# Fusing the inverse-standard-deviation arithmetic of the layer norm on GpSimd and dropping two constant columns

A Trainium2 kernel in Tile, reviewed for correctness before it was run.

## The reference

~~~python
import numpy as np
import jax
import jax.numpy as jnp
def _softmax(x, axis=-1):
    return jax.nn.softmax(x, axis=axis)
def _gelu(x):
    return jax.nn.gelu(x, approximate=True)
def _silu(x):
    return jax.nn.silu(x)
def _sigmoid(x):
    return jax.nn.sigmoid(x)
def _layernorm(x, axis=-1, eps=1e-05):
    m = jnp.mean(x, axis=axis, keepdims=True)
    v = jnp.var(x, axis=axis, keepdims=True)
    return (x - m) / jnp.sqrt(v + eps)
def _scatter_add(tgt, idx, src, axis=0):
    return tgt.at[idx].add(src)
def _segment_sum(src, seg, n):
    return jax.ops.segment_sum(src, seg, n)
kernel_name = 'mk_xattn_seq_d1_seqx_r2_da25b8'
def setup_inputs(seed: int=0):
    np.random.seed(seed)
    _w = jnp.asarray
    def _rec_inputs():
        import jax
        import jax.numpy as jnp
        _rk = jax.random.key(seed)
        x = -0.0002928 + 1 * jax.random.normal(jax.random.fold_in(_rk, 1), (4, 2048, 512), jnp.float32)
        _lenS = 2048 - jax.random.randint(jax.random.fold_in(_rk, 7), (4,), 0, max(1, 2048 // 4) + 1, jnp.int32)
        _lenS2 = 77 - jax.random.randint(jax.random.fold_in(_rk, 8), (4,), 0, max(1, 77 // 4) + 1, jnp.int32)
        _ctx_1024P = jax.random.normal(jax.random.fold_in(_rk, 11), (4, 16, 512), jnp.float32)
        _ctx_1024c = jax.random.dirichlet(jax.random.fold_in(_rk, 511), 0.3 * jnp.ones((16,), jnp.float32), (4, 77))
        _ctx_1024t = jnp.einsum('bsk,bkd->bsd', _ctx_1024c, _ctx_1024P)
        _ctx_1024t = _ctx_1024t * jax.lax.rsqrt(jnp.mean(jnp.square(_ctx_1024t)) + 1e-12) * 0.953939
        ctx_1024 = -1.39393e-06 + 0.999914 * (_ctx_1024t + 0.3 * jax.random.normal(jax.random.fold_in(_rk, 611), (4, 77, 512), jnp.float32))
        _validS = jnp.arange(2048)[None, :] < _lenS[:, None]
        _validS2 = jnp.arange(77)[None, :] < _lenS2[:, None]
        _causal = jnp.tril(jnp.ones((2048, 2048), dtype=bool))
        mask_BxSxS2_bk1 = jnp.broadcast_to(_validS2[:, None, :], (4, 2048, 77))
        return (x, ctx_1024, mask_BxSxS2_bk1)
    x, ctx_1024, mask_BxSxS2_bk1 = _rec_inputs()
    def _L0_xattn_setup():
        import jax, jax.numpy as jnp
        import numpy as np
        B, S, D, H = (2, 1024, 512, 16)
        HD = D // H
        EPS = 1e-05
        key = jax.random.key(seed)
        ks = jax.random.split(key, 9)
        q = jax.random.normal(ks[0], (B, S, D), dtype=jnp.float32)
        k = jax.random.normal(ks[1], (B, S, D), dtype=jnp.float32)
        v = jax.random.normal(ks[2], (B, S, D), dtype=jnp.float32)
        sc = 1.0 / np.sqrt(D)
        wq = jax.random.normal(ks[3], (D, D), dtype=jnp.float32) * sc
        wk = jax.random.normal(ks[4], (D, D), dtype=jnp.float32) * sc
        wv = jax.random.normal(ks[5], (D, D), dtype=jnp.float32) * sc
        wo = jax.random.normal(ks[6], (D, D), dtype=jnp.float32) * sc
        gamma = jnp.ones((D,), dtype=jnp.float32)
        beta = jnp.zeros((D,), dtype=jnp.float32)
        causal = ~jnp.tril(jnp.ones((S, S), dtype=bool))
        mask = jnp.broadcast_to(causal, (B, S, S))
        return {'q': q, 'k': k, 'v': v, 'wq': wq, 'wk': wk, 'wv': wv, 'wo': wo, 'gamma': gamma, 'beta': beta, 'mask': mask}
    _L0_xattn_all = _L0_xattn_setup()
    _L0_xattn_in = {k: v for k, v in _L0_xattn_all.items() if k in ('wq', 'wk', 'wv', 'wo', 'gamma', 'beta')}
    del _L0_xattn_all
    return {'x': x, 'ctx_1024': ctx_1024, 'mask_BxSxS2_bk1': mask_BxSxS2_bk1, 'L0_xattn_wq': _L0_xattn_in['wq'], 'L0_xattn_wk': _L0_xattn_in['wk'], 'L0_xattn_wv': _L0_xattn_in['wv'], 'L0_xattn_wo': _L0_xattn_in['wo'], 'L0_xattn_gamma': _L0_xattn_in['gamma'], 'L0_xattn_beta': _L0_xattn_in['beta']}
def reference(x, ctx_1024, mask_BxSxS2_bk1, L0_xattn_wq, L0_xattn_wk, L0_xattn_wv, L0_xattn_wo, L0_xattn_gamma, L0_xattn_beta):
    import jax
    import jax.numpy as jnp
    def _L0_xattn_ref(q, k, v, wq, wk, wv, wo, gamma, beta, mask):
        import jax, jax.numpy as jnp
        import numpy as np
        B, S, D, H = (2, 1024, 512, 16)
        HD = D // H
        EPS = 1e-05
        Bq, Lq, _ = q.shape
        Lk = k.shape[1]
        qs = (q @ wq).reshape(Bq, Lq, H, HD).transpose(0, 2, 1, 3)
        ks_ = (k @ wk).reshape(Bq, Lk, H, HD).transpose(0, 2, 1, 3)
        vs = (v @ wv).reshape(Bq, Lk, H, HD).transpose(0, 2, 1, 3)
        scores = jnp.einsum('bhqd,bhkd->bhqk', qs, ks_) / jnp.sqrt(jnp.float32(HD))
        scores = jnp.where(mask[:, None, :, :], -jnp.inf, scores)
        attn_w = jax.nn.softmax(scores, axis=-1)
        attn = jnp.einsum('bhqk,bhkd->bhqd', attn_w, vs)
        attn = attn.transpose(0, 2, 1, 3).reshape(Bq, Lq, H * HD)
        out = attn @ wo + q
        mu = jnp.mean(out, axis=-1, keepdims=True)
        var = jnp.mean((out - mu) ** 2, axis=-1, keepdims=True)
        return (out - mu) / jnp.sqrt(var + EPS) * gamma + beta
    x = _L0_xattn_ref(x, ctx_1024, ctx_1024, L0_xattn_wq, L0_xattn_wk, L0_xattn_wv, L0_xattn_wo, L0_xattn_gamma, L0_xattn_beta, mask_BxSxS2_bk1)
    return x
_drawn_inputs = setup_inputs
def setup_inputs(seed=0):
    import zlib
    import numpy as np
    out = dict(_drawn_inputs(seed))
    spreads = {'L0_xattn_gamma': (1.0, 0.2), 'L0_xattn_beta': (0.0, 0.1)}
    factors = {}
    for name, (base, spread) in spreads.items():
        noise = np.random.default_rng([zlib.crc32(name.encode()), seed]).standard_normal(out[name].shape)
        drawn = base * np.exp(spread * noise) if base else spread * noise
        out[name] = jnp.asarray(drawn.astype(out[name].dtype))
    for name, factor in factors.items():
        out[name] = (out[name] * factor).astype(out[name].dtype)
    return out
~~~

## The kernel before

This version passed the check below.

~~~python
import contextlib
from contextlib import ExitStack
import concourse.bass as bass
import concourse.tile as tile
from concourse import mybir
from concourse._compat import with_exitstack
F32 = mybir.dt.float32
F32R = mybir.dt.float32r
BF16 = mybir.dt.bfloat16
U8 = mybir.dt.uint8
AF = mybir.ActivationFunctionType
ALU = mybir.AluOpType
AX = mybir.AxisListType
PSUM = bass.MemoryType.PSUM
P = 128
D = 512
H = 16
HD = 32
NK = 77
TAIL_K = 19
NK2 = NK + TAIL_K
NP = H // 2
PW = 160
GH = 4
NG = H // GH
KW = 4 * NK + D
HEADS = [GH * g + j for j in range(GH) for g in range(NG)]
NC_D = D // P
BLK = 256
GRP = 2 * BLK
PLACES = []
for b in range(4):
    cuts = sorted({0, NK - TAIL_K, NK} | ({48} if b < 3 else set()) | {k for k in range(NK) if (b * NK + k) % P == 0})
    for k0, k1 in zip(cuts, cuts[1:]):
        PLACES += [(b, k0, k1, a) for a in ((None,) if k0 < NK - TAIL_K else (0, 1))]
MASKED = -3.38e38
EPS = 1.0e-5
WARM = 9
SR = 64
NPB = 3
KSCALE = 1.0 / HD**0.5
LAST = 56
ORDER = """
E l0 l2 R1 R0 R3 C2 C0 C1 C3 g5 A0 A1 A3 A2 H2 p i3 g4 i2 S0 I2 j2 S1 T0.1 e0.1 T0.2 H0 T0.0 j3 e0.0 T1.0 T0.3 e0.2
T1.1 Q4 T1.2 e0.3 F0 T1.3 I0 e1.2 r0 n0 S2 q4 e1.0 S3 T2.3 T2.0 Q7 N Y0 x1 Q5 i5 F1 e1.1 F3 R2 e1.3 j5 i4 t0 T2.2 r1
F2 n1 e2.2 g6 T3.3 T3.0 T3.2 T2.1 j4 t1 P0.3s P0.2s P0.0s P0.5s e3.3 Q6 q6 G0 q7 B0 B2 e2.0 G3 G1 D0 e2.1 q5 e3.2 T3.1
P0.9s e2.3 r2 e3.1 e3.0 i6 G2 g7 P0.10s P0.11s S4 T4.3 e4.3 P0.7s T4.2 P0.8s i7 e4.2 B1 r3 Z1.s T4.0 e4.0 n2 T4.1 t2
Z0.s Q10 P0.4s n3 t3 P0.6s D2 P0.1s Z3.s S6 T6.2 T6.0 j6 D1 T6.3 P1.3s q10 T6.1 e4.1 r4 P1.0s P1.5s Q9 q9 e6.0 S5 T5.2
T5.0 e6.1 P1.2s P1.1s P1.8s j7 Q14 Z16.s P1.6s n4 t4 S7 Z2.s T7.3 e5.2 e6.3 e6.2 e7.3 T7.0 e7.0 T7.2 T5.3 T5.1 r6
P1.11s T7.1 e7.1 e7.2 q14 P1.10s P1.9s P1.7s P1.4s Q8 q8 Q11 q11 r7 Q13 n6 t6 e5.3 e5.1 e5.0 S9 T9.0 n7 T9.3 t7 r5 n5
V1 a1.1 a1.0 b1.0 x0 g8 i8 j8 g9 b1.1 T9.1 V0 a0.1 T9.2 Z8.s b0.1 x3 Z15.s O2 L1 i9 x2 S8 P3.6s P3.2s P3.8s j9 t5 e9.1
a0.0 b0.0 e9.2 e9.0 +2 T8.3 e8.3 T8.1 e8.1 =24.8 T8.0 e8.0 s2 T8.2 O3 +3 s3 q13 v1 P3.10s Z14.s P3.0s O0 P3.7s P3.9s
P3.1s Z4.s P3.5s e9.3 S10 T10.2 +0 Y1 Z13.s P3.4s x4 T10.3 e8.2 P3.11s P2.7s P2.8s P3.3s T10.1 e10.3 r9 k3 e10.1 T10.0
e10.0 e10.2 r8 n8 f3 P2.5s P2.6s n9 )3 Z5.s P2.4s O1 +1 Q15 q15 s1 t8 Q12 q12 S11 T11.2 T11.1 e11.2 T11.3 e11.3 k2 V3
S12 a3.0 a3.1 s0 v0 k0 P2.1s P2.9s f2 r10 n10 t9 P2.10s P2.3s P2.11s P2.0s P2.2s g11 b3.0 T12.2 Z9.s w3 e11.1 e12.2
i11 j11 b3.1 Z11.s x7 f0 P4.0s P4.1s P4.9s P4.5s P4.8s g10 x5 P4.3s Q18 T12.1 q18 T12.0 T12.3 e12.3 T11.0 e11.0 P4.6s
x6 P4.4s O7 +7 S13 t10 s7 r11 n11 T13.2 T13.3 V2 a2.0 T13.0 P4.11s T13.1 P4.10s P4.7s P4.2s a2.1 b2.1 t11 P5.5s )2 k1
f1 Q19 O6 P5.3s P5.2s P5.10s P5.4s e12.0 S14 T14.1 T14.3 e12.1 r12 n12 T14.0 T14.2 b2.0 +6 s6 P5.9s w2 g12 e13.2 P5.0s
i10 j10 q19 P5.6s P5.8s t12 Q17 q17 Q16 )0 e13.0 e13.3 e14.2 e13.1 r13 n13 v3 )1 S15 T15.2 T15.3 e14.3 P5.11s P5.7s
=16.8 V4 a4.0 L2 P5.1s T15.0 q16 g13 w0 T15.1 t13 P6.9s O5 +5 e14.1 e14.0 r14 x8 S16 s5 k6 f6 T16.0 T16.1 T16.3 w1 n14
T16.2 t14 O4 P6.2s P6.0s P6.3s Q21 q21 i12 e15.2 a4.1 k7 f7 j12 )7 +4 b4.0 b4.1 x11 P6.7s P6.10s Q22 q22 e15.0 e15.1
i13 e15.3 e16.3 e16.1 P6.8s r15 n15 e16.2 S17 T17.2 g14 P6.6s V5 a5.0 a5.1 e17.2 T17.1 T17.0 T17.3 x9 P6.5s s4 t15
P7.2s P6.1s P6.4s b5.0 P7.10s S18 T18.3 P6.11s e16.0 r16 O9 +9 T18.2 Q20 T18.0 q20 O8 +8 P7.1s s9 v2 e17.0 k5 s8 P7.6s
)6 j13 n16 t16 T18.1 e17.1 e18.2 e18.3 e17.3 r17 f5 v4 k9 n17 P7.5s w6 g15 P7.7s P7.9s Z6.s P7.0s )5 P7.11s f9 )9 S19
T19.3 T19.0 T19.2 Q23 q23 Q25 q25 V6 T19.1 t17 b5.1 S20 T20.2 T20.3 e18.0 e18.1 r18 P7.4s T20.0 w7 n18 k8 e19.0 i14
O11 a6.1 b6.1 T20.1 a6.0 b6.0 e19.3 x10 P7.8s P7.3s t18 O10 w9 P8.5s P8.2s P8.9s +11 P8.1s w5 e19.1 e19.2 r19 P8.0s
s11 +10 k4 n19 e20.3 s10 v5 e20.1 S21 T21.1 P8.11s x13 x12 f8 )8 P8.6s P8.3s P8.10s V7 a7.1 e20.0 a7.0 t19 Z7.s P8.8s
P9.4s T21.2 P9.2s Q24 q24 b7.0 P9.10s e21.1 i15 P9.9s Z10.s P9.5s e20.2 P8.7s P8.4s w8 T21.0 T21.3 j14 O12 P9.6s S22
T22.0 +12 T22.3 k10 k11 r20 n20 T22.2 T22.1 P9.0s O13 +13 P9.7s P9.11s e22.0 g17 s13 e21.2 e22.1 e21.0 P9.8s Z12.s
e21.3 P9.3s s12 v6 j15 b7.1 e22.2 Q26 x14 q26 t20 Q27 q27 r21 n21 S23 T23.3 T23.0 T23.1 g16 P9.1s e22.3 r22 V8 a8.1
b8.1 k13 e23.0 x15 a8.0 f4 t21 e23.3 e23.1 T23.2 e23.2 S24 T24.2 e24.2 T24.1 )4 b8.0 Q29 i17 n22 T24.3 f10 i16 )10 q29
T24.0 t22 f13 )13 e24.0 O14 +14 r23 e24.1 s14 S25 T25.0 T25.3 e25.3 n23 j16 T25.1 x16 O16 +16 e25.1 O15 +15 t23 s15 v7
O17 S26 T26.3 j17 e24.3 k15 T26.0 T25.2 P10.8s P10.4s r24 n24 V9 P10.7s P10.2s T26.1 k14 P10.0s w10 P10.6s P10.5s w13
P10.9s x17 P10.11s w4 +17 P10.1s P10.10s a9.1 b9.1 P10.3s e26.3 P11.5s s17 a9.0 e25.2 e25.0 T26.2 P11.3s P11.8s P11.7s
P11.1s P11.4s s16 v8 e26.0 k17 b9.0 f15 x19 P11.10s P11.2s Q28 q28 Q31 q31 g18 r25 n25 t24 P11.11s k12 g19 f17 k16 f16
)15 Q30 e26.1 q30 S27 T27.2 T27.3 T27.1 e27.2 V10 T27.0 e27.0 x18 e26.2 a10.1 t25 S28 T28.1 T28.2 f11 )11 r26 n26
P11.6s T28.0 P11.0s )17 P11.9s T28.3 w15 O19 +19 a10.0 b10.0 t26 P12.8s P12.0s P12.9s P12.3s w11 Q33 e27.3 P12.2s
P12.5s e28.1 e27.1 r27 f14 n27 b10.1 i19 i18 P12.7s O18 +18 s18 S29 T29.0 s19 v9 e28.2 w17 V11 a11.1 a11.0 T29.3 e28.3
b11.0 x23 P12.10s e28.0 k18 j18 t27 P12.4s x20 T29.2 e29.2 P12.1s O20 +20 O21 P13.8s P12.11s P13.5s P13.1s P12.6s
T29.1 P13.3s e29.1 e29.3 )14 w14 P13.2s s20 S30 j19 )16 T30.1 b11.1 T30.0 r28 n28 T30.3 e29.0 r29 e30.1 e30.0 k19
T30.2 e30.2 Q35 q35 Q32 q32 t28 S31 T31.1 T31.3 e31.3 T31.0 P13.0s q33 P13.9s x21 +21 w16 f18 n29 t29 T31.2 Q34 g20
P13.7s f19 )19 f12 e30.3 =40.8 q34 s21 O23 +23 )12 i20 j20 e31.2 =32.8 V12 a12.1 b12.1 a12.0 S32 T32.0 e32.0 T32.3 g21
P13.4s Q37 v10 k21 r30 n30 P13.11s P13.6s q37 T32.2 T32.1 P13.10s b12.0 x24 w19 O22 x22 +22 e31.0 s22 P14.1s e31.1 r31
s23 t30 S33 P14.2s T33.3 T33.0 P14.5s x25 P14.6s e32.3 k20 V13 w12 P14.0s a13.0 a13.1 e32.1 )18 g22 P14.11s P14.3s
e33.0 i21 x26 P14.7s f21 P14.9s n31 t31 f20 )20 P14.8s O25 T33.2 +25 O24 P14.4s P14.10s e33.2 e32.2 T33.1 e33.1 +24
P15.10s S34 T34.0 T34.2 e34.2 )21 s25 r32 T34.3 s24 Q39 q39 b13.1 e34.3 e33.3 P15.6s P15.7s j21 n32 v12 k24 w20 v11
k25 k23 T34.1 e34.1 e34.0 Q36 t32 r33 q36 b13.0 Q38 q38 w21 P15.2s P15.1s P15.8s P15.5s P15.4s P15.11s P15.0s S35
T35.2 T35.1 T35.0 P15.9s x27 P15.3s k22 V14 a14.1 a14.0 g23 n33 t33 P16.4s P16.7s f24 S36 T36.2 T36.1 P16.10s P16.8s
T36.3 r34 b14.1 f25 T36.0 e35.2 e35.0 e36.1 T35.3 )24 w24 P16.2s )25 n34 t34 O27 +27 P16.11s P16.6s w18 Q40 q40 O26
+26 S37 T37.2 T37.1 x29 T37.0 b14.0 P16.0s P16.9s f22 )22 e35.1 i22 e35.3 f23 )23 i23 r35 n35 j22 s27 V15 s26 v13 t35
T37.3 w22 P16.1s e36.0 x28 e37.1 e36.3 e36.2 P16.3s Q43 q43 e37.2 e37.0 a15.1 e37.3 r36 O29 k26 S38 T38.2 T38.0 T38.3
T38.1 e38.1 e38.0 P16.5s P17.1s P17.2s P17.6s O28 +29 +28 s28 s29 P17.7s g24 n36 r37 t36 j23 b15.1 a15.0 b15.0 v14
P17.0s f26 Q41 q41 n37 e38.2 P17.10s P17.8s P17.4s k27 w23 x31 k28 Q42 q42 S39 T39.2 P17.5s w25 T39.1 T39.3 e38.3 f27
k29 i24 P17.11s V16 a16.0 t37 j24 e39.3 r38 b16.0 n38 x30 P17.3s P17.9s S40 T40.3 T40.1 T39.0 e40.3 e39.1 P18.10s
P18.11s P18.8s P18.3s x32 P18.2s )26 P18.1s P18.6s P18.9s x33 O30 +30 s30 T40.0 O31 +31 t38 Q47 T40.2 a16.1 e39.0
e39.2 r39 n39 f28 s31 v15 b16.1 e40.2 e40.0 f29 )29 )28 S41 T41.3 e40.1 e41.3 T41.2 t39 V17 g25 T41.0 a17.1 T41.1
e41.2 L3 P18.4s P18.7s Q45 r40 w26 P18.5s b17.1 P18.0s P19.6s g27 n40 w28 P19.8s q47 Q44 q44 k31 f31 k30 f30 a17.0 i25
j25 S42 T42.1 P19.0s P19.1s P19.7s O33 e41.1 e41.0 )27 T42.0 T42.2 T42.3 e42.3 b17.0 O32 r41 +33 e42.0 s33 t40 S43 +32
e42.2 P19.9s P19.10s T43.2 P19.3s x34 w29 T43.0 P19.11s P19.2s T43.3 g26 x35 P19.5s P19.4s e42.1 T43.1 r42 n41 n42 s32
v16 t41 e43.3 V18 a18.0 a18.1 Q46 Q50 )31 =48.8 e43.1 e43.0 q46 q45 P20.5s i27 j27 P20.3s S44 P20.1s P20.9s x38 w27
q50 b18.0 P20.10s P20.7s T44.1 T44.0 x37 w31 T44.2 t42 O34 k33 T44.3 f33 e43.2 i26 k32 e44.0 e44.1 S45 T45.0 r43
P20.2s P20.6s T45.1 e45.1 P20.4s e44.2 T45.3 e45.3 +34 s34 Q48 O35 b18.1 q48 +35 s35 T45.2 e44.3 j26 r44 n43 t43 )30
f32 v17 n44 e45.2 )33 k35 P20.11s w30 Q51 V19 e45.0 P20.0s k34 a19.1 S46 T46.3 T46.2 T46.0 e46.0 P20.8s P21.9s e46.2
e46.3 )32 T46.1 e46.1 Q49 b19.1 f34 )34 r45 t44 f35 )35 S47 T47.1 T47.0 e47.1 =56.8 P21.0s n45 q49 O36 x36 g29 i29
a19.0 +36 q51 T47.2 T47.3 r46 n46 j29 O37 +37 s37 b19.0 P21.7s P21.3s P21.6s t45 s36 P21.4s e47.3 e47.2 e47.0 S48
T48.2 T48.1 w34 x39 P21.11s g28 P21.1s r47 P21.8s V20 a20.0 b20.0 P21.2s e48.2 v18 w33 k37 P21.5s n47 P21.10s x40
P22.5s P22.1s f37 )37 k36 e48.1 w32 P22.0s P22.3s O39 +39 T48.3 s39 O38 T48.0 +38 s38 v19 t47 P22.6s P22.10s Q54 q54
P22.4s f36 )36 a20.1 e48.0 i28 j28 t46 k39 f39 )39 S49 V21 x41 P22.9s w37 P22.2s P22.11s e48.3 P23.5a a21.1 b20.1
P23.2s k38 f38 T49.0 r48 n48 w36 P23.11a T49.1 e49.1 e49.0 P22.8s Q53 T49.3 e49.3 b21.1 q53 T49.2 e49.2 a21.0 g30
P22.7s O40 P23.6s +40 S50 x43 T50.2 T50.0 e50.0 P23.3s T50.3 e50.3 s40 b21.0 O41 +41 s41 v20 )38 g31 P23.9s x42 T50.1
e50.1 r49 P23.10s n49 e50.2 k40 f40 )40 k41 P23.1s P23.4s t48 x45 Q52 q52 P23.8s P23.7s Q55 q55 S51 T51.3 e51.3 T51.1
T51.2 r50 n50 V22 a22.0 a22.1 P23.0a i31 j31 t49 e51.1 P24.10a S52 T52.0 T52.2 e51.2 e52.2 T52.1 T52.3 b22.0 f41 )41
O43 +43 T51.0 w40 w38 P24.2s P24.9a P24.1a P24.0s P24.11s t50 b22.1 e51.0 e52.3 e52.0 P24.6s O42 r51 n51 P24.7s s43
+42 w39 P24.4s S53 T53.0 s42 v21 T53.3 e53.0 P24.3a x44 i30 V23 a23.0 j30 P24.5s t51 P25.6s P25.4s w35 P24.8s T53.2
T53.1 e52.1 e53.1 r52 n52 b23.0 k43 f43 e53.3 k42 x47 P25.2s P25.8s Q59 O45 +45 s45 q59 x49 S54 T54.0 P25.0s T54.2
P25.9s P25.5s e53.2 e54.0 e54.2 T54.3 )43 P25.3g w43 P25.1s O44 +44 s44 x46 a23.1 v22 Q58 t52 f42 S55 T55.3 r53 n53
k44 k45 T55.1 e54.3 T54.1 e54.1 T55.2 e55.2 P25.10a q58 T55.0 P25.7a Q56 Q57 V24 a24.0 e55.1 t53 q57 q56 S56 b23.1 O47
)42 f44 )44 T56.0 T56.2 x58 w42 a24.1 b24.1 w44 r54 T56.1 T56.3 +47 b24.0 s47 P26.5s P25.11s P26.3s P26.4g e55.3 e56.0
f45 )45 P26.8g P26.6g P26.1s O46 e55.0 r55 +46 s46 n54 t54 O49 +49 x59 P26.0s x61 P26.7g S57 T57.1 T57.0 e56.1 T57.2
x48 e56.3 w45 e56.2 r56 v23 k46 P26.11s P26.10g T57.3 V25 P26.9a P26.2a w41 x57 x63 x53 e57.0 n55 t55 P27.5s S58
P27.6s T58.2 a25.0 e57.3 e57.2 e57.1 n56 P27.9s P27.8g T58.0 a25.1 e58.0 f46 P27.1g )46 Q60 k47 P27.0s w46 x50 x60 q60
b25.0 P27.11g r57 n57 T58.3 T58.1 e58.1 e58.2 t56 e58.3 Q62 S59 T59.3 s49 T59.1 T59.2 q62 P27.10g x62 e59.3 P27.4a O48
+48 r58 s48 b25.1 f47 P27.3g T59.0 P27.2g t57 P27.7a Q61 q61 )47 w47 e59.2 Q63 q63 v24 k48 k49 V26 a26.0 b26.0 n58
P28.4g x52 P28.0s S60 T60.3 T60.1 P28.10g x51 x55 P28.5s P28.1s T60.2 f49 P28.6g P28.3g P28.2g e59.0 e59.1 r59 n59 f48
P28.7g a26.1 b26.1 P28.11a T60.0 t58 O50 +50 V27 e60.1 e60.2 e60.3 P28.8s S61 T61.3 T61.0 T61.2 )49 e60.0 t59 O51 +51
T61.1 P28.9a a27.1 r60 s51 e61.3 b27.1 e61.2 s50 O52 P29.8s P29.5s S62 T62.1 T62.0 P29.9s e61.0 T62.3 P29.10s P29.11a
e61.1 r61 P29.2s a27.0 P29.6s P29.4g P29.3g P29.7g +52 b27.0 O53 +53 P29.0g n60 t60 P29.1g x56 e62.0 x54 v25 k51 T62.2
e62.3 k50 w49 e62.1 V28 a28.1 a28.0 n61 t61 P30.8s f51 )48 w48 P30.5g P30.3g f50 S63 T63.1 T63.2 T63.3 T63.0 b28.1
e62.2 e63.1 P30.2a r62 n62 )51 P30.6s P30.0s P30.4s P30.1s b28.0 P30.9s P30.11s P30.10s O55 O54 V29 +54 s53 +55 s52
v26 t62 P30.7s U62.11s U62.5g e63.0 e63.3 a29.1 b29.1 U62.0s U62.6s e63.2 a29.0 h63.1 h63.0 m63.0 m63.1 U62.7s k52
b29.0 O57 &57 ~57 U62.3s U62.9s U62.2s O56 s55 s54 U62.10a t63 U63.1s U63.2s y57 U63.4s O59 &59 V30 a30.0 a30.1 f52
v27 ~59 U63.8g &56 s56 y56 U62.8a U63.0s U63.7g U62.4a U63.3g U63.6g b30.0 b30.1 U62.1s U63.10g U63.9a k54 U63.5s
U63.11s O58 &58 s58 y58 u56 u59 y59 )52 w52 u58 O61 &61 z59 u57 z57 z58 w57 O60 k55 f55 k53 w59 &60 z56 ~61 y61 W62
c62 d62 f54 u61 z61 )55 W63 X63 w51 w56 w58 )54 w54 ~60 y60 u60 )50 c63 d63 f53 z60 w60 w55 w61 w50 O62 &62 s62 u62
y62 O63 s63 )53 w53 z62 w62 u63 y63 z63 w63
"""
ALONE = {int(w[1:]) for w in ORDER.split() if w[0] in "u@"}
SLOTS = {
    "mm": (
        "5012367450123456702315467023614372546310642574032165070153462705627345064723517024635120462314507614"
        "2304312567025341025430167234501453701274301560147325614530716354027146325410637250463421573064213075"
        "1320764137601264710267045312604123576201746217450632471427635142367052065732410637247652043102653706"
        "2534705632015436205461720302176203651724631250467315462753406127034207364512063742103747063217453162"
        "7405361276524134527106345610273260715627341073426501375064"
    ),
    "q": "1010101010101010",
    "xth": "10101010101010101",
    "xtl": "10101010101010101",
    "xtf": "010101010101010110101010101010",
    "PT": "10100101010101010101010101010101011",
    "B": "0101011010101010101010101010101010",
    "AH": "1001010101010101010101010101010101",
    "AL": "1001010101010101010101010101010101",
    "o": "765401234567215640520163527645132045173620154730264705316407215",
    "nm": "0120120121021021021021021021021021021021021021021021021021021021",
    "sum": "0120120121021021021021021021021021021021021021021021021021021021",
    "ri": "0120120120102102102102102102102102102102102102102102102102102102",
    "st": "012012012012012012012012012012012012012012012012012012012012",
    "mv": "0120120120120102102102102102",
    "rn": "0120121020120120120120120120",
    "mb": "0101",
    "m8": "0000",
}
@with_exitstack
def xattn_layernorm(
    ctx: ExitStack,
    tc: tile.TileContext,
    x: bass.AP,
    xT: bass.AP,
    xT0: bass.AP,
    kin: bass.AP,
    mask: bass.AP,
    wq: bass.AP,
    wv: bass.AP,
    wo: bass.AP,
    gamma: bass.AP,
    beta: bass.AP,
    out: bass.AP,
):
    nc = tc.nc
    NB = mask.shape[0]
    TPB = mask.shape[2]
    NT = NB * TPB
    NBLK = NT // 2
    ctx.enter_context(tc.manual_schedule())
    const = ctx.enter_context(tc.tile_pool(name="const", bufs=1))
    sb = ctx.enter_context(tc.tile_pool(name="sb", bufs=1))
    tiny = ctx.enter_context(tc.tile_pool(name="tiny", bufs=1))
    ps = ctx.enter_context(tc.tile_pool(name="ps", bufs=1, space=PSUM))
    slots = {tag: iter(places) for tag, places in SLOTS.items()}
    def buf(shape, dtype, tag, name):
        pool = tiny if shape[-1] <= H else sb
        return pool.tile(shape, dtype, tag=tag + next(slots[tag]), name=name)
    def once(held, key, shape, dtype, tag):
        if key not in held:
            held[key] = buf(shape, dtype, tag, f"{tag}_{key}")
        return held[key]
    def bank(name):
        return ps.tile([P, 512], F32, tag="mm" + next(slots["mm"]), name=name)
    const.tile([P, 96], F32, name="pad")
    wqh = const.tile([P, NC_D, D], F32R, name="wqh")
    wql = const.tile([P, NC_D, D], F32R, name="wql")
    woh = const.tile([P, NC_D, D], F32R, name="woh")
    wol = const.tile([P, NC_D, D], F32R, name="wol")
    kct = const.tile([P, NG, NB, NK2], F32, name="kct")
    vsb = const.tile([NK2, NB, 2, D // 2], F32, name="vsb")
    gam = const.tile([P, D], F32, name="gam")
    bet = const.tile([P, D], F32, name="bet")
    small = const.tile([P, 128], F32, name="small")
    ident = const.tile([P, D // 2], F32, name="ident")
    ident = ident[:, :P]
    mhalf, mneg, gates, eps = small[:, 0:2], small[:, 2:4], small[:, 4:5], small[:, 6:8]
    pbuf = [const.tile([P, NP, PW], F32, name=f"pbuf{i}") for i in range(NPB)]
    stage_a = buf([P, 2 * NC_D * D], F32, "PT", name="stage_a")
    stage_b = buf([P, 2, NC_D, D], F32, "PT", name="stage_b")
    wq_f = buf([P, NC_D, D], F32, "B", name="wq_f")
    kin_f = stage_a[:, : NC_D * KW].rearrange("p (c w) -> p c w", c=NC_D)
    ctx_h = buf([P, NC_D, NB * NK2], F32R, "B", name="ctx_h")
    wvh = [buf([P, D], F32R, "o", name=f"wvh{c}") for c in range(NC_D)]
    wv2 = [buf([P, 2, D], F32R, t, name=f"wvl{t}") for t in ("AH", "AL")]
    wvl = [wv2[c // 2][:, c % 2] for c in range(NC_D)]
    ctx_2 = [buf([P, 2, NB * NK2], F32R, t, name=f"ctx_l{t}") for t in ("AH", "AL")]
    ctx_s = [[ctx_h[:, c, : NB * NK], ctx_2[c // 2][:, c % 2, : NB * NK]] for c in range(NC_D)]
    def wview(w, c):
        return w[c * P : (c + 1) * P, :]
    def split(hi, lo, src):
        nc.scalar.copy(hi, src)
        nc.vector.tensor_tensor(lo, src, hi.bitcast(F32), ALU.subtract)
    def keys_of(h):
        return slice(TAIL_K, NK2) if h % 2 == 0 else slice(0, NK)
    fx, xh, xl, qd, qp, pts, m8s, mbs = {}, {}, {}, {}, {}, {}, {}, {}
    scs, nmax, sums, bts, ahs, als, pas = {}, {}, {}, {}, {}, {}, {}
    od, pos, mvs, rns, vd, ris, parts = {}, {}, {}, {}, {}, {}, {}
    ends, tmps = {}, {}
    pe_words = [w for w in ORDER.split() if w[0] in "HBQSVWXO"]
    def load_xT(g, c):
        fx[g, c] = buf([P, 2, GRP], F32, "xtf", name=f"xtf_{g}_{c}")
        nc.sync.dma_start(fx[g, c], xT[g, :, c : c + 2])
    def cast_xT(g, c):
        nc.scalar.copy(once(xh, g, [P, NC_D, GRP], F32R, "xth")[:, c : c + 2], fx[g, c])
    def split_xT(g, c):
        l = once(xl, g, [P, NC_D, GRP], F32R, "xtl")
        return nc.gpsimd.tensor_tensor(l[:, c : c + 2], fx.pop((g, c)), xh[g][:, c : c + 2].bitcast(F32), ALU.subtract)
    def q_rows(pq, m, g, rs):
        n = 0
        for c in range(NC_D):
            for w, r in ((wqh, xh), (wqh, xl), (wql, xh)):
                nc.tensor.matmul(pq, w[:, c, m * P : (m + 1) * P], r[g][:, c, rs], start=(n == 0), stop=(n == 11))
                n += 1
    def q_visit(g, m):
        pq = qp[g, m] = bank(f"pq_{g}_{m}")
        if g:
            q_rows(pq, m, g, slice(0, GRP))
        else:
            for i in range(2):
                q_rows(pq[:, i * BLK : (i + 1) * BLK], m + i, 0, slice(BLK, GRP))
    def q_evac(g, m):
        pq = qp.pop((g, m))
        if g:
            nc.vector.tensor_copy(once(qd, g, [P, NG, GRP], F32, "q")[:, m, :], pq)
        else:
            nc.vector.tensor_copy(qd[0][:, m : m + 2, BLK:], pq.rearrange("p (m r) -> p m r", m=2))
    def keys_part(pks, c):
        terms = ((woh, 0), (woh, 1), (wol, 0))
        steps = [(n, m) for n in range(3) for m in range(NG)] if c == 0 else [(n, m) for m in range(NG) for n in range(3)]
        for n, m in steps:
            w, i = terms[n]
            nc.tensor.matmul(
                pks[m][:, : NB * NK],
                w[:, c, m * P : (m + 1) * P],
                ctx_s[c][i],
                start=(c == 0 and n == 0),
                stop=(c == NC_D - 1 and n == 2),
            )
    def keys_evac(m, eng):
        pk = pks[m][:, : NB * NK].rearrange("p (b k) -> p b k", b=NB)
        for dst, src in ((kct[:, m, :, TAIL_K:], pk), (kct[:, m, :, :TAIL_K], pk[:, :, NK - TAIL_K :])):
            if eng is nc.scalar:
                eng.activation(dst, src, AF.Copy, scale=KSCALE)
            else:
                eng.tensor_scalar(dst, src, KSCALE, None, ALU.mult)
    def value_zeros():
        for a, z0 in ((0, 64), (1, 32), (1, 64)):
            nc.gpsimd.memset(vsb[z0 : z0 + 32, :, a], 0.0)
    def values(g):
        pv = vd[g] = bank(f"pv_{g}")
        rows = slice(g * P, min(g * P + P, NB * NK))
        n = 0
        for c in range(NC_D):
            for i, v in ((0, wvh), (0, wvl), (1, wvh)):
                nc.tensor.matmul(pv[: rows.stop - rows.start], ctx_s[c][i][:, rows], v[c], start=(n == 0), stop=(n == 11))
                n += 1
    def values_evac(g, eng):
        rows = min(P, NB * NK - g * P)
        vr = vd[g, 1] = buf([P, D], F32, "o", name=f"v_{g}")
        if eng is nc.scalar:
            eng.copy(vr[:rows], vd.pop(g)[:rows])
        else:
            eng.tensor_copy(vr[:rows], vd.pop(g)[:rows])
    def place(n, queue):
        b, k0, k1, cols = PLACES[n]
        g, r0 = divmod(b * NK + k0, P)
        src = vd[g, 1][r0 : r0 + k1 - k0].rearrange("p (a d) -> p a d", a=2)
        a = slice(0, 2) if cols is None else slice(cols, cols + 1)
        z0 = k0 + TAIL_K if cols == 1 else k0
        queue.dma_start(vsb[z0 : z0 + k1 - k0, b, a], src[:, a])
    def load_wv(c):
        nc.sync.dma_start(stage_b[:, 0, c], wview(wv, c))
    def cast_wv(c):
        nc.gpsimd.dma_start(wvh[c], wview(wv, c))
    def gate():
        nc.gpsimd.tensor_copy(gates, wq_f[:, NC_D - 1, D - 1 :])
    def split_wv(c):
        return nc.vector.tensor_tensor(wvl[c], stage_b[:, 0, c], wvh[c].bitcast(F32), ALU.subtract)
    def load_wo(c):
        nc.sync.dma_start(stage_b[:, 1, c], wview(wo, c))
    def cast_wo():
        nc.gpsimd.dma_start(woh, wo.rearrange("(c p) e -> p c e", p=P))
    def load_affine(i):
        nc.sync.dma_start((gam, bet)[i], (gamma, beta)[i].to_broadcast((P, D)))
    def split_wo(c):
        return nc.vector.tensor_tensor(wol[:, c], stage_b[:, 1, c], woh[:, c].bitcast(F32), ALU.subtract)
    def idents():
        nc.gpsimd.memset(ident, 0.0)
        nc.gpsimd.affine_select(ident, ident, [[-1, P]], ALU.not_equal, 1.0, base=0, channel_multiplier=1)
    def load_mask(b):
        m8s[b] = buf([P, TPB, NK2], U8, "m8", f"m8_{b}")
        nc.sync.dma_start(m8s[b], mask[b])
    def mask_bias(t, n, eng=None):
        b, t0 = divmod(t, TPB)
        ts = slice(t0, t0 + n)
        mb = once(mbs, b, [P, TPB, NK2], BF16, "mb")
        if eng is nc.scalar:
            eng.activation(mb[:, ts], m8s[b][:, ts], AF.Copy, scale=MASKED)
        else:
            return (nc.gpsimd if b else nc.vector).tensor_scalar(mb[:, ts], m8s[b][:, ts], MASKED, None, ALU.mult)
    def wait_for(later, earlier, reason):
        info = mybir.DependencyInfo(mybir.DependencyClass.Sync, mybir.DependencyReason.DATA)
        tc.add_manual_dep(later.ins, earlier.ins.name, info, reason=reason)
    def early_waits(mm, t):
        after = pe_words[pe_words.index(f"S{t}") + 1]
        for part in parts[int(after[1:])] if after[0] == "V" else ():
            wait_for(mm, part, "values' product waits ahead of the scores")
    def scores(t):
        qs, first = qd[t // 4], True
        rs = slice((t % 4) * P, (t % 4) * P + P)
        sc = scs[t] = [bank(f"sc_{t}_{j}") for j in range(GH)]
        for g in range(NG):
            for r0 in range(0, P, SR):
                for j in range(GH):
                    q = slice(HD * j, HD * (j + 1))
                    mm = nc.tensor.matmul(
                        sc[j][r0 : r0 + SR, g * NK : (g + 1) * NK],
                        qs[q, g, rs.start + r0 : rs.start + r0 + SR],
                        kct[q, g, t // TPB, keys_of(j)],
                        start=True,
                        stop=True,
                    )
                    if first:
                        early_waits(mm, t)
                    first = False
    def maxima(t, lo, hi):
        pb = pbuf[t % NPB]
        mb = mbs[t // TPB]
        nm = once(nmax, t, [P, H], F32, "nm")
        for h in HEADS[lo:hi]:
            g, j = divmod(h, GH)
            nc.vector.tensor_tensor_reduce(
                pb[:, h // 2, (h % 2) * NK : (h % 2 + 1) * NK],
                scs[t][j][:, g * NK : (g + 1) * NK],
                mb[:, t % TPB, keys_of(h)],
                -1.0,
                3.0e38,
                ALU.add,
                ALU.min,
                accum_out=nm[:, h : h + 1],
            )
    def exps(t, lo, hi):
        pb = pbuf[t % NPB]
        sm = once(sums, t, [P, H], F32, "sum")
        for h in HEADS[lo:hi]:
            nc.scalar.activation(
                pb[:, h // 2, (h % 2) * NK : (h % 2 + 1) * NK],
                pb[:, h // 2, (h % 2) * NK : (h % 2 + 1) * NK],
                AF.Exp,
                bias=nmax[t][:, h : h + 1],
                scale=-1.0,
                accum_out=sm[:, h : h + 1],
            )
    def recip(t):
        nc.vector.reciprocal(once(ris, t, [P, H], F32, "ri"), sums[t])
    def normalise(t):
        pv = pbuf[t % NPB][:, :, : 2 * NK].rearrange("p q (a k) -> p q a k", a=2)
        rv = ris[t].rearrange("p (q a) -> p q a", a=2)[:, :, :, None]
        return nc.gpsimd.tensor_tensor(pv, pv, rv.to_broadcast((P, NP, 2, NK)), ALU.mult)
    def half_view(ap, r):
        return ap.rearrange("p (g r a) -> p g r a", r=2, a=2)[:, :, r]
    def recip_half(t, r):
        nc.vector.reciprocal(half_view(once(ris, t, [P, H], F32, "ri"), r), half_view(sums[t], r))
    def normalise_half(t, r):
        pv = pbuf[t % NPB].rearrange("p (g r) w -> p g r w", r=2)[:, :, r, : 2 * NK]
        pv = pv.rearrange("p g (a k) -> p g a k", a=2)
        rv = half_view(ris[t], r)[:, :, :, None]
        nc.gpsimd.tensor_tensor(pv, pv, rv.to_broadcast((P, NG, 2, NK)), ALU.mult)
    def transp(t):
        b, tt = divmod(t, 2)
        bt = once(bts, b, [P, 5, 2 * NP * 32], F32, "B")
        if b < NBLK - 1:
            bt = bt.rearrange("p c (q t r) -> p c q t r", q=NP, t=2)[:, :, :, tt, :]
        else:
            bt = bt.rearrange("p c (t q r) -> p c q t r", q=NP, t=2)[:, :, :, tt, :]
        nc.vector.transpose(
            bt.rearrange("p c q r -> p q c r"),
            pbuf[t % NPB].rearrange("p q (c r) -> p q c r", c=5),
        )
    def regroup_part(b, n, queue, cols=slice(0, 2 * NP * 32)):
        pt = once(pts, b, [P, 4, 2, 2 * NP * 32], F32, "PT")
        c, i = divmod(n, 4)
        bt = bts[b][32 * i : 32 * i + 32, :, cols]
        src = bt[:, 2:3].to_broadcast((32, 2, cols.stop - cols.start)) if c == 2 else bt[:, c : c + 4 : 3]
        parts.setdefault(b, []).append(queue.dma_start(pt[32 * c : 32 * c + 32, i, :, cols], src))
    def regroup_tile(t, n, queue):
        tt = t % 2
        regroup_part(t // 2, n, queue, slice(tt * NP * 32, (tt + 1) * NP * 32))
    def av(b):
        pt = pts[b].rearrange("p i a (q t r) -> p i a q t r", q=NP, t=2)
        for i in range(2):
            pas[b, i] = bank(f"pa_{b}_{i}")
        for g in range(NG):
            for j in range(GH):
                h = g * GH + j
                nc.tensor.matmul(
                    pas[b, g // 2][HD * j : HD * (j + 1), (g % 2) * BLK : (g % 2 + 1) * BLK],
                    vsb[:, 2 * b // TPB, h % 2, HD * (h // 2) : HD * (h // 2 + 1)],
                    pt[:NK2, :, h % 2, h // 2].rearrange("p i t r -> p t i r"),
                    start=True,
                    stop=True,
                )
    def av_tile(t):
        b, tt = divmod(t, 2)
        pt = pts[b].rearrange("p i a (t q r) -> p i a t q r", q=NP, t=2)
        pas[b, tt] = bank(f"pa_{b}_{tt}")
        for g in range(NG):
            for j in range(GH):
                h = g * GH + j
                nc.tensor.matmul(
                    pas[b, tt][HD * j : HD * (j + 1), g * P : (g + 1) * P],
                    vsb[:, t // TPB, h % 2, HD * (h // 2) : HD * (h // 2 + 1)],
                    pt[:NK2, :, h % 2, tt, h // 2],
                    start=True,
                    stop=True,
                )
    def at_part(a, b, i, by_tile):
        if by_tile:
            return a[:, :, i * P : (i + 1) * P], pas[b, i].rearrange("p (m r) -> p m r", m=NG)
        return a[:, 2 * i : 2 * i + 2], pas[b, i].rearrange("p (m r) -> p m r", m=2)
    def av_hi(b, i, by_tile=False):
        nc.scalar.copy(*at_part(once(ahs, b, [P, NG, BLK], F32R, "AH"), b, i, by_tile))
    def av_lo(b, i, by_tile=False):
        l, pv = at_part(once(als, b, [P, NG, BLK], F32R, "AL"), b, i, by_tile)
        nc.vector.tensor_tensor(l, pv, at_part(ahs[b], b, i, by_tile)[0].bitcast(F32), ALU.subtract)
    def load_x(t):
        if t < LAST:
            od[t] = buf([P, D], F32, "o", name=f"o_{t}")
        else:
            od[t] = once(ends, t // 4, [P, 4, D], F32, "xth" if t < LAST + 4 else "xtl")[:, t % 4]
        nc.sync.dma_start(od[t], x[t * P : (t + 1) * P, :])
    def resid(t):
        pos[t] = bank(f"po_{t}")
        nc.tensor.matmul(pos[t], ident, od[t], start=True, stop=False)
    def o_proj(t):
        b, tt = divmod(t, 2)
        rs = slice(tt * P, tt * P + P)
        ah, al = ahs[b], als[b]
        first = t not in pos
        if first:
            pos[t] = bank(f"po_{t}")
        for c in range(NC_D):
            for n, (a, w) in enumerate(((ah, woh), (ah, wol), (al, woh))):
                nc.tensor.matmul(
                    pos[t],
                    a[:, c, rs],
                    w[:, c, :],
                    start=(first and c == 0 and n == 0),
                    stop=(c == NC_D - 1 and n == 2),
                )
    def residual(t):
        nc.vector.tensor_tensor(od[t], pos.pop(t), od[t], ALU.add)
    def residual_psum(t):
        nc.vector.tensor_tensor(pos[t], pos[t], od[t], ALU.add)
    def hold(t):
        nc.scalar.copy(once(tmps, t // 2, [P, 2, D], F32, "xtf")[:, t % 2], pos.pop(t))
    def residual_late(t):
        nc.gpsimd.tensor_tensor(od[t], tmps[t // 2][:, t % 2], od[t], ALU.add)
    def moments(t):
        b, tt = divmod(t, 2)
        st = buf([P, 6], F32, "st", name=f"st_{t}")
        nc.vector.bn_stats(st, od[t])
        nc.vector.bn_aggr(once(mvs, b, [P, 2, 2], F32, "mv")[:, tt, :], st)
    def rsqrt(b):
        rn = rns[b] = buf([P, 2, 2], F32, "rn", name=f"rn_{b}")
        mv = mvs[b]
        nc.gpsimd.tensor_tensor(rn[:, 0, :], mv[:, :, 1], eps, ALU.add)
        nc.gpsimd.tensor_tensor(rn[:, 0, :], rn[:, 0, :], mhalf, ALU.pow)
        nc.gpsimd.tensor_tensor(rn[:, 1, :], mv[:, :, 0], rn[:, 0, :], ALU.mult)
        nc.gpsimd.tensor_tensor(rn[:, 1, :], rn[:, 1, :], mneg, ALU.mult)
    def scale(t):
        o = od[t]
        tt = t % 2
        rn = rns[t // 2]
        nc.scalar.activation(o, o, AF.Identity, bias=rn[:, 1, tt : tt + 1], scale=rn[:, 0, tt : tt + 1])
    def gain(t):
        return nc.gpsimd.tensor_tensor(od[t], od[t], gam, ALU.mult)
    def shift(t):
        return nc.gpsimd.tensor_tensor(od[t], od[t], bet, ALU.add)
    def store(t):
        nc.sync.dma_start(out[t * P : (t + 1) * P, :], od.pop(t))
    def moments_one(t):
        st = buf([P, 6], F32, "st", name=f"st_{t}")
        nc.vector.bn_stats(st, pos.get(t, od[t]))
        mvs[t, 1] = tiny.tile([P, 4], F32, tag="mvt", bufs=len(ALONE), name=f"mvt_{t}")
        nc.vector.bn_aggr(mvs[t, 1][:, :2], st)
    def moments_act(t):
        mv = mvs[t, 1] = tiny.tile([P, 4], F32, tag="mvt", bufs=len(ALONE), name=f"mvt_{t}")
        nc.scalar.activation(od[t], pos[t], AF.Identity, scale=1.0 / D, accum_out=mv[:, 0:1])
        nc.scalar.activation(mv[:, 3:4], mv[:, 0:1], AF.Identity, scale=-(D**-0.5))
        nc.scalar.activation(od[t], pos[t], AF.Square, bias=mv[:, 3:4], scale=D**-0.5, accum_out=mv[:, 1:2])
    def rsqrt_one(t):
        mv = mvs[t, 1]
        nc.gpsimd.tensor_tensor(mv[:, 2:3], mv[:, 1:2], eps[:, :1], ALU.add)
        nc.gpsimd.tensor_tensor(mv[:, 2:3], mv[:, 2:3], mhalf[:, :1], ALU.pow)
    def recip_one(t):
        nc.vector.reciprocal(mvs[t, 1][:, 2:3], mvs[t, 1][:, 2:3])
    def shift_one(t):
        mv = mvs[t, 1]
        nc.gpsimd.tensor_scalar(mv[:, 3:4], mv[:, 0:1], mv[:, 2:3], -1.0, ALU.mult, ALU.mult)
    def scale_one(t):
        mv = mvs[t, 1]
        nc.scalar.activation(od[t], pos.pop(t, od[t]), AF.Identity, bias=mv[:, 3:4], scale=mv[:, 2:3])
    def centre(t):
        v = pos.get(t, od[t])
        nc.vector.scalar_tensor_tensor(v, v, mvs[t, 1][:, 0:1], gam, ALU.subtract, ALU.mult)
    def finish(t):
        nc.vector.scalar_tensor_tensor(od[t], pos.pop(t, od[t]), mvs[t, 1][:, 2:3], bet, ALU.mult, ALU.add)
    nc.gpsimd.memset(mhalf, -0.5)
    nc.gpsimd.memset(mneg, -1.0)
    nc.gpsimd.memset(eps, EPS)
    for pb in pbuf:
        nc.gpsimd.memset(pb[:, :, 2 * NK :], 0.0)
    pw = bank("pw")
    one = nc.const_aps.tensor(1.0, (P, 512), BF16)
    for i in range(WARM):
        nc.tensor.matmul(pw, one[:, :P], one, start=True, stop=True)
    for c in range(0, NC_D, 2):
        fx[0, c] = buf([P, 2, GRP], F32, "xtf", name=f"xtf_0_{c}")
    xh[0] = buf([P, NC_D, GRP], F32R, "xth", name="xth_0")
    xl[0] = buf([P, NC_D, GRP], F32R, "xtl", name="xtl_0")
    qd[0] = buf([P, NG, GRP], F32, "q", name="q_0")
    x0h, x0l = xh[0][:, :, :BLK], xl[0][:, :, :BLK]
    f0 = {c: fx[0, c].rearrange("p c r -> p (c r)").rearrange("p (h c r) -> p h c r", h=2, c=2) for c in (0, 2)}
    for c in range(NC_D):
        nc.sync.dma_start(kin_f[:, c], kin[:, c])
    for c in range(0, NC_D, 2):
        nc.sync.dma_start(f0[c][:, 0], xT0[0, :, c : c + 2])
        nc.sync.dma_start(wq_f[:, c], wview(wq, c))
        nc.sync.dma_start(wq_f[:, c + 1], wview(wq, c + 1))
    load_mask(0)
    for c in range(0, NC_D, 2):
        nc.sync.dma_start(f0[c][:, 1], xT0[1, :, c : c + 2])
    value_zeros()
    pks = [bank(f"pk_{m}") for m in range(NG)]
    for c in range(NC_D):
        ctx_f, wk_f = kin_f[:, c, : NB * NK], kin_f[:, c, NB * NK :]
        if c == 0:
            nc.vector.tensor_copy(ctx_s[c][0], ctx_f)
            nc.scalar.copy(woh[:, c], wk_f)
            nc.vector.tensor_tensor(ctx_s[c][1], ctx_f, ctx_s[c][0].bitcast(F32), ALU.subtract)
            nc.vector.tensor_tensor(wol[:, c], wk_f, woh[:, c].bitcast(F32), ALU.subtract)
        else:
            split(ctx_s[c][0], ctx_s[c][1], ctx_f)
            split(woh[:, c], wol[:, c], wk_f)
        keys_part(pks, c)
    pq0 = [bank(f"pq_0_{m}") for m in range(NG)]
    for c in range(NC_D):
        split(x0h[:, c], x0l[:, c], f0[c // 2 * 2][:, 0, c % 2])
        split(wqh[:, c], wql[:, c], wq_f[:, c])
        for m in range(NG):
            for n, (w, r) in enumerate(((wqh, x0h), (wqh, x0l), (wql, x0h))):
                nc.tensor.matmul(
                    pq0[m][:, :BLK],
                    w[:, c, m * P : (m + 1) * P],
                    r[:, c, :],
                    start=(c == 0 and n == 0),
                    stop=(c == NC_D - 1 and n == 2),
                )
    for m in range(0, NG, 2):
        keys_evac(m, nc.scalar)
        keys_evac(m + 1, nc.vector)
    for c in range(0, NC_D, 2):
        split(xh[0][:, c : c + 2, BLK:], xl[0][:, c : c + 2, BLK:], f0[c][:, 1])
    mask_bias(0, TPB)
    for m in range(0, NG, 2):
        nc.scalar.copy(qd[0][:, m, :BLK], pq0[m][:, :BLK])
        nc.vector.tensor_copy(qd[0][:, m + 1, :BLK], pq0[m + 1][:, :BLK])
    for c in range(0, NC_D, 2):
        fx[1, c] = stage_a[:, c * GRP : (c + 2) * GRP].rearrange("p (c r) -> p c r", c=2)
    q4, by = H // 4, {"s": nc.sync, "a": nc.scalar, "g": nc.gpsimd}
    ops = {
        "H": lambda k, part: q_visit(0, k), "I": lambda k, part: q_evac(0, k),
        "E": lambda k, part: gate(), "A": lambda k, part: load_wv(k), "C": lambda k, part: cast_wv(k),
        "F": lambda k, part: split_wv(k), "B": lambda k, part: values(k), "D": lambda k, part: values_evac(k, nc.vector),
        "o": lambda k, part: values_evac(k, nc.scalar),
        "R": lambda k, part: load_wo(k), "p": lambda k, part: cast_wo(), "G": lambda k, part: split_wo(k),
        "Y": lambda k, part: load_affine(k), "N": lambda k, part: idents(),
        "L": lambda k, part: load_mask(k), "M": mask_bias, "=": lambda k, part: mask_bias(k, part, nc.scalar),
        "l": lambda k, part: nc.sync.dma_start(fx[1, k], xT[1, :, k : k + 2]),
        "g": lambda k, part: load_xT(k // 2, k % 2 * 2),
        "i": lambda k, part: cast_xT(k // 2, k % 2 * 2), "j": lambda k, part: split_xT(k // 2, k % 2 * 2),
        "Q": lambda k, part: q_visit(*divmod(k, 4)), "q": lambda k, part: q_evac(*divmod(k, 4)),
        "S": lambda k, part: scores(k), "T": lambda k, part: maxima(k, q4 * part, q4 * part + q4),
        "e": lambda k, part: exps(k, q4 * part, q4 * part + q4), "r": lambda k, part: recip(k),
        "n": lambda k, part: normalise(k), "h": recip_half, "m": normalise_half, "t": lambda k, part: transp(k),
        "V": lambda k, part: av(k), "W": lambda k, part: av_tile(k), "a": av_hi, "b": av_lo,
        "c": lambda k, part: av_hi(k // 2, k % 2, True), "d": lambda k, part: av_lo(k // 2, k % 2, True),
        "x": lambda k, part: load_x(k), "X": lambda k, part: resid(k), "O": lambda k, part: o_proj(k),
        "+": lambda k, part: residual(k), "&": lambda k, part: residual_psum(k),
        "~": lambda k, part: moments_act(k), "s": lambda k, part: (moments_one if k in ALONE else moments)(k),
        "v": lambda k, part: rsqrt(k), "k": lambda k, part: scale(k), "f": lambda k, part: gain(k), ")": lambda k, part: shift(k),
        "u": lambda k, part: rsqrt_one(k), "y": lambda k, part: centre(k), "z": lambda k, part: finish(k),
        "w": lambda k, part: store(k), "*": lambda k, part: hold(k), "#": lambda k, part: residual_late(k),
        "$": lambda k, part: recip_one(k),
        "@": lambda k, part: (rsqrt_one(k), recip_one(k), shift_one(k)), "%": lambda k, part: scale_one(k),
    }
    shared = None
    for word in ORDER.split():
        op, (k, part) = word[0], (word[1:] + ".").split(".")[:2]
        if op in "PU":
            (regroup_part if op == "P" else regroup_tile)(int(k), int(part[:-1]), by[part[-1]])
        elif op == "Z":
            place(int(k), by[part])
        else:
            ins = ops[op](int(k or 0), int(part or 0))
            if op in "FG":
                shared = ins
            elif shared and op in "jnf)":
                wait_for(ins, shared, "VectorE's pass over two tiles of SBUF is begun ahead of GpSimd's")
                shared = None
def kernel(
    x,
    ctx_1024,
    mask_BxSxS2_bk1,
    L0_xattn_wq,
    L0_xattn_wk,
    L0_xattn_wv,
    L0_xattn_wo,
    L0_xattn_gamma,
    L0_xattn_beta,
):
    import numpy as np
    import concourse.bacc as bacc
    from concourse.bass_utils import run_bass_kernel_spmd
    x = np.asarray(x)
    c = np.asarray(ctx_1024)
    mk = np.asarray(mask_BxSxS2_bk1)
    B, S, Dm = x.shape
    NKc = c.shape[1]
    N = B * S
    xf = np.ascontiguousarray(x.reshape(N, Dm))
    arrays = {
        "x": xf,
        "xT": np.ascontiguousarray(xf.reshape(N // GRP, GRP, Dm // P, P).transpose(0, 3, 2, 1)),
        "xT0": np.ascontiguousarray(xf[:GRP].reshape(2, BLK, Dm // P, P).transpose(0, 3, 2, 1)),
        "kin": np.ascontiguousarray(
            np.concatenate(
                [
                    c.reshape(B * NK, Dm // P, P).transpose(2, 1, 0),
                    np.asarray(L0_xattn_wk).reshape(Dm // P, P, Dm).transpose(1, 0, 2),
                ],
                2,
            )
        ),
        "mask": np.ascontiguousarray(
            np.concatenate([mk[..., NK - TAIL_K :], mk], 2).reshape(B, S // P, P, NK2).transpose(0, 2, 1, 3)
        ),
        "wq": np.ascontiguousarray(L0_xattn_wq),
        "wv": np.ascontiguousarray(np.asarray(L0_xattn_wv).reshape(Dm, NP, 2, HD).transpose(0, 2, 1, 3).reshape(Dm, Dm)),
        "wo": np.ascontiguousarray(L0_xattn_wo),
        "gamma": np.ascontiguousarray(L0_xattn_gamma).reshape(1, Dm),
        "beta": np.ascontiguousarray(L0_xattn_beta).reshape(1, Dm),
    }
    nc = bacc.Bacc("TRN2", target_bir_lowering=False, num_devices=1, dynamic_dma_scratch_size=8192)
    args = [
        nc.dram_tensor(n, a.shape, mybir.dt.from_np(a.dtype), kind="ExternalInput").ap() for n, a in arrays.items()
    ]
    o = nc.dram_tensor("out", (N, Dm), F32, kind="ExternalOutput").ap()
    with tile.TileContext(nc, schedule_with_timeline_sim=True) as tc:
        xattn_layernorm(tc, *args, o)
    r = run_bass_kernel_spmd(nc, [arrays], core_ids=[0])
    return r.results[0]["out"].reshape(B, S, Dm)
~~~

## The change

The layer norm needs 1/sqrt(var + eps) and, for paired tiles, -mean/sqrt(var + eps). GpSimd computed these with four small tensor-tensor instructions per pair of tiles, or two per single tile, using constant columns for eps, -0.5 and -1. The change fuses each two-step chain into one `scalar_tensor_tensor` with eps and -1 as immediates. That halves the instruction count and removes the `eps` and `mneg` columns with their memsets.

~~~diff
--- before.py
+++ after.py
@@ -208,9 +208,9 @@
     bet = const.tile([P, D], F32, name="bet")
     small = const.tile([P, 128], F32, name="small")
     ident = const.tile([P, D // 2], F32, name="ident")
     ident = ident[:, :P]
-    mhalf, mneg, gates, eps = small[:, 0:2], small[:, 2:4], small[:, 4:5], small[:, 6:8]
+    mhalf, gates = small[:, 0:2], small[:, 4:5]
     pbuf = [const.tile([P, NP, PW], F32, name=f"pbuf{i}") for i in range(NPB)]
     stage_a = buf([P, 2 * NC_D * D], F32, "PT", name="stage_a")
     stage_b = buf([P, 2, NC_D, D], F32, "PT", name="stage_b")
     wq_f = buf([P, NC_D, D], F32, "B", name="wq_f")
@@ -499,12 +499,10 @@
         nc.vector.bn_aggr(once(mvs, b, [P, 2, 2], F32, "mv")[:, tt, :], st)
     def rsqrt(b):
         rn = rns[b] = buf([P, 2, 2], F32, "rn", name=f"rn_{b}")
         mv = mvs[b]
-        nc.gpsimd.tensor_tensor(rn[:, 0, :], mv[:, :, 1], eps, ALU.add)
-        nc.gpsimd.tensor_tensor(rn[:, 0, :], rn[:, 0, :], mhalf, ALU.pow)
-        nc.gpsimd.tensor_tensor(rn[:, 1, :], mv[:, :, 0], rn[:, 0, :], ALU.mult)
-        nc.gpsimd.tensor_tensor(rn[:, 1, :], rn[:, 1, :], mneg, ALU.mult)
+        nc.gpsimd.scalar_tensor_tensor(rn[:, 0, :], mv[:, :, 1], EPS, mhalf, ALU.add, ALU.pow)
+        nc.gpsimd.scalar_tensor_tensor(rn[:, 1, :], mv[:, :, 0], -1.0, rn[:, 0, :], ALU.mult, ALU.mult)
     def scale(t):
         o = od[t]
         tt = t % 2
         rn = rns[t // 2]
@@ -526,10 +524,9 @@
         nc.scalar.activation(mv[:, 3:4], mv[:, 0:1], AF.Identity, scale=-(D**-0.5))
         nc.scalar.activation(od[t], pos[t], AF.Square, bias=mv[:, 3:4], scale=D**-0.5, accum_out=mv[:, 1:2])
     def rsqrt_one(t):
         mv = mvs[t, 1]
-        nc.gpsimd.tensor_tensor(mv[:, 2:3], mv[:, 1:2], eps[:, :1], ALU.add)
-        nc.gpsimd.tensor_tensor(mv[:, 2:3], mv[:, 2:3], mhalf[:, :1], ALU.pow)
+        nc.gpsimd.scalar_tensor_tensor(mv[:, 2:3], mv[:, 1:2], EPS, mhalf[:, :1], ALU.add, ALU.pow)
     def recip_one(t):
         nc.vector.reciprocal(mvs[t, 1][:, 2:3], mvs[t, 1][:, 2:3])
     def shift_one(t):
         mv = mvs[t, 1]
@@ -542,10 +539,8 @@
         nc.vector.scalar_tensor_tensor(v, v, mvs[t, 1][:, 0:1], gam, ALU.subtract, ALU.mult)
     def finish(t):
         nc.vector.scalar_tensor_tensor(od[t], pos.pop(t, od[t]), mvs[t, 1][:, 2:3], bet, ALU.mult, ALU.add)
     nc.gpsimd.memset(mhalf, -0.5)
-    nc.gpsimd.memset(mneg, -1.0)
-    nc.gpsimd.memset(eps, EPS)
     for pb in pbuf:
         nc.gpsimd.memset(pb[:, :, 2 * NK :], 0.0)
     pw = bank("pw")
     one = nc.const_aps.tensor(1.0, (P, 512), BF16)
~~~

## The check

The check is the build for the chip, then a run in the instruction-level simulator with its race detector on. The run must end, and the outputs must be finite and agree with the reference within bounds. The ways it can end:

A. it passes
B. a data race: two accesses to the same memory (SBUF, PSUM or DRAM) that nothing orders, a PSUM bank conflict among them
C. a semaphore race: a wait that different increments can meet, or an increment or clear that is not ordered with a wait and can change what the wait sees
D. deadlock or hang: instructions wait on each other for ever, whether the build finds the cycle, the simulator stops, or the run times out
E. NaN or inf turns up in an output or on the way
F. wrong values: finite, but they differ from the reference by more than the check allows
G. a read of memory that was never written or still holds another tile's data, or an access out of bounds
H. the build refuses the kernel: no space, an operand or instruction that the hardware rules do not allow, or a check of the builder such as low-precision accumulation
I. the chip stops the program with an error

## The review, before the run

**Reach of the change.** `ORDER` holds `v0` to `v27` and `u56` to `u63`. GpSimd therefore goes from 28·4 + 8·2 = 128 tiny instructions to 28·2 + 8 = 64. Every tile of the output depends on them.

**Leftover names.** `eps` and `mneg` were read only in `rsqrt` and `rsqrt_one` and filled by the two deleted memsets. No reader remains. `EPS` is a module constant. `mhalf` keeps its memset and `gates` keeps column 4. Safe.

**Arguments.** The existing call in `finish` gives the order out, in0, scalar, in1, op0, op1. The new calls follow it: `mv[:, :, 1], EPS, mhalf, ALU.add, ALU.pow`. Safe.

**Shapes and dtypes.** `rn[:, 0, :]`, `mv[:, :, 1]` (step 2) and `mhalf` are all [128, 2] fp32. In `rsqrt_one` the operands are [128, 1]. All lie in SBUF and start at partition 0, so neither the PSUM ban on GpSimd nor a quadrant mismatch applies.

**Numerics.** (var + eps)^-0.5 and (mean·-1)·rstd are the same formulas as before. The variance is non-negative and eps is positive, so `pow` sees a positive base. Sign and operand order are right: the immediate joins in0 first, then in1 is the exponent. Safe.

**Ordering.** `rn[:, 0, :]` is written by the first instruction and read by the second, as before, and the framework tracks it. Each GpSimd core reads only its own partitions. `mv` comes from `bn_aggr`, or from `moments_act` for the tiles with a `~` word. `scale` and `finish` read the results through tracked tiles. No new unordered pair is seen.

**Slots.** "rn" has 28 slot characters for 28 `rsqrt` calls. The tag is still first written by the first instruction of `rsqrt`, so rotation over three slots is unchanged. "mvt" has `len(ALONE)` = 8 buffers for 8 tiles. Engine order is fixed by `manual_schedule()` and the new instructions stand where the old chains stood, so no new wait cycle arises.

**Uninitialised reads.** `mv[:, 2:3]` was written and then read in place. It is now only written here and later read by `finish`. Both columns of `mv[:, :, 1]` come from the two `moments` calls of the pair.

**`wait_for` bookkeeping.** `shared` acts only on the words `jnf)`. `v` and `u` were never in that set.

**Least trust: `nc.gpsimd.scalar_tensor_tensor`.** This opcode has passed the check only on VectorE, in `centre` and `finish`. GpSimd has run `tensor_tensor` (with `pow` too), `tensor_scalar`, `tensor_copy`, `memset` and `affine_select`. A method on the engine object does not show that the chip's Pool engine has the instruction. The Trainium skill's "GPSIMD Engine Reference" describes a software dispatcher that looks up an entry for each opcode, so support is per opcode. Its common operations do not name this one. "VectorE: DVE Perf Modes" does name it, among the instructions whose start partitions the back end compares.

The older code points the same way. It built whole constant columns so that plain `tensor_tensor` could add eps and multiply by -1. It also spends a ScalarE `scale` plus GpSimd `gain` and `shift` on each ordinary tile. With this opcode on GpSimd, the `centre`/`finish` pair would do the same work in two GpSimd instructions and free ScalarE. In so heavily tuned a kernel, that avoidance suggests the instruction is not accepted on this engine. If so, code generation for the chip refuses it before any simulation, whatever the simulator's generic ALU would compute.

The counter-argument is that GpSimd is programmable and the arithmetic is ordinary. No line of the code or the pages states a refusal outright.

Chances: A 31%, B 1%, C 1%, D 1%, E 1%, F 2%, G 1%, H 61%, I 1%.

Forecast: H.

## The result

The version was refused by the build.

~~~text
ValueError: I-1451: Engine Pool is invalid for TensorScalarPtr instruction. Must be DVE. A scalar_tensor_tensor runs only on the Vector engine (DVE), and the compiler refuses the program. Use nc.vector.scalar_tensor_tensor
  line 692, in kernel: xattn_layernorm(tc, *args, o)
  line 637, in xattn_layernorm: ins = ops[op](int(k or 0), int(part or 0))
  line 623, in <lambda>: "v": lambda k, part: rsqrt(k), "k": lambda k, part: scale(k), "f": lambda k, part: gain(k), ")": lambda k, part: shift(k),
  line 503, in rsqrt: nc.gpsimd.scalar_tensor_tensor(rn[:, 0, :], mv[:, :, 1], EPS, mhalf, ALU.add, ALU.pow)
~~~

## Why

The fault is the engine, not the arithmetic. The change replaces small GpSimd `tensor_tensor` chains with a fused instruction on the same engine. In `rsqrt` the first new line is `nc.gpsimd.scalar_tensor_tensor(rn[:, 0, :], mv[:, :, 1], EPS, mhalf, ALU.add, ALU.pow)`.

The builder represents this call as a TensorScalarPtr instruction. The tool says "Engine Pool is invalid for TensorScalarPtr instruction. Must be DVE." Pool is the internal name of GpSimd, and DVE that of VectorE. The message adds that a `scalar_tensor_tensor` "runs only on the Vector engine (DVE)".

The order of events follows from the traceback. `kernel` calls `xattn_layernorm`, whose loop over `ORDER` reaches a `v` word and calls `rsqrt`. The `ValueError` comes out of that call, while the instruction is being created. The first `v` word in `ORDER` is `v1`, after `s3` and `q13`, and nothing later in the list was traced. No schedule was completed and no simulation began, so ordering, slots, NaN and values played no part.

Two more lines make the same request and were never reached: the second call in `rsqrt`, with `ALU.mult, ALU.mult`, and the call in `rsqrt_one`. By the wording of the message they would be refused too (not run). Correcting only the reported line would move the refusal to the next one.

The other edits have nothing to do with the refusal. These are the dropped `mneg` and `eps` views and their two memsets. They matter only for a repair that goes back to `tensor_tensor`, which needs both columns again.

No repair was run. The smallest edit follows the tool's advice. All three calls become `nc.vector.scalar_tensor_tensor`, with operands unchanged (not run):

~~~python
nc.vector.scalar_tensor_tensor(rn[:, 0, :], mv[:, :, 1], EPS, mhalf, ALU.add, ALU.pow)
nc.vector.scalar_tensor_tensor(rn[:, 1, :], mv[:, :, 0], -1.0, rn[:, 0, :], ALU.mult, ALU.mult)
nc.vector.scalar_tensor_tensor(mv[:, 2:3], mv[:, 1:2], EPS, mhalf[:, :1], ALU.add, ALU.pow)
~~~

This removes the cause, because `centre` and `finish` already use that instruction on VectorE in the version that passed. It also moves 28·2 + 8 = 64 small instructions into VectorE's queue, under a hand-written order that had them on GpSimd.

To keep the work on GpSimd, restore the six `tensor_tensor` lines with `eps`, `mneg` and their memsets. That is the earlier version, which passed.

The evidence does not settle whether VectorE accepts `ALU.pow` or an immediate scalar in this instruction, since the kernel uses `pow` only on GpSimd, and `centre` and `finish` pass a [128, 1] column as the scalar. It does not settle how the moved work would change the timing, or whether anything else in the changed version would fail after the build. A two-operation `nc.gpsimd.tensor_scalar` with two immediates is also untested here.

## On a chip

No program reaches a chip, because the tool message says the compiler refuses it, so there is no wrong result or hang to suffer there. The message presents the limit as a rule of the instruction, which runs only on VectorE, and not as a simulator's objection. What GpSimd would do if handed the instruction is not shown.

## The review in hindsight

The forecast was right. The deciding step was to list which instructions had passed on which engine: "This opcode has passed the check only on VectorE, in `centre` and `finish`." It then refused to take the existence of `nc.gpsimd.scalar_tensor_tensor` as proof of support.

There are two real flaws. The review says GpSimd had run `tensor_scalar`, but no word in `ORDER` reaches such a call. The GpSimd branch of `mask_bias` needs an `M` word, and `shift_one` needs an `@` word. `ORDER` has neither, and the `=` words pass `nc.scalar`. The claim did not affect the verdict, but it would mislead a reader who chose `nc.gpsimd.tensor_scalar` as a proven replacement.

The review also placed the refusal at "code generation for the chip". The traceback shows it raised inside the builder call, while `ORDER` was still being traced.

The argument that a tuned kernel would already have used the opcode on GpSimd was circumstantial. It pointed the right way but proved nothing.

## What to carry to other kernels

When a change fuses instructions or swaps an opcode, check that the new opcode is legal on the engine that will run it. A method on the engine object does not show this, and neither does the same call passing on another engine. When counting an opcode as proven on an engine, confirm that a call to it is actually reached and not merely written in a helper. After such a refusal, correct every call of the same kind, since the build here stopped at the first.
